# Transformer decoder layer: two attention stages and a feed-forward network

A Trainium2 kernel in raw Bass, and a series of changes to it. Each change is traced through the code, then its result is given.

The attention part runs 32 units of four heads, 16 for self attention and 16 for masked cross attention, and a feed-forward part over 16 chunks of the hidden dimension follows. In each unit PE forms scores once for their maxima, VectorE reduces them into `m_cols`, and `transpose_max` turns the result into rows 96 to 99 of an M bank in PSUM. Those rows are copied below the queries in `stackQ`, where rows of a negated identity in `stackK` make the second score matmul subtract the maximum before ScalarE's `Exp`. Many fp32 operands are split into high and low float32r parts, mostly with ScalarE writing the high part (VectorE for `hidH`) and VectorE or GpSimd the low part. PE, ScalarE, VectorE and SP each walk their own list, sorted by place (`PE_ORDER`, `ACT_ORDER`, `DVE_ORDER`, `SP_ORDER`), and counting semaphores such as `g_done`, `m_copied`, `p_ready` and `stored` order the engines over shared banks and buffers.

## The inputs

The reference program's inputs, by name, type and shape:

~~~text
x: float32 [4, 512, 512]
ctx_512: float32 [4, 1601, 128]
L0_attn_wq: float32 [512, 512]
L0_attn_bq: float32 [512]
L0_attn_wk: float32 [512, 512]
L0_attn_bk: float32 [512]
L0_attn_wv: float32 [512, 512]
L0_attn_bv: float32 [512]
L0_attn_wo: float32 [512, 512]
L0_attn_bo: float32 [512]
L0_xattn_Wq: float32 [512, 512]
L0_xattn_Wkv_expand: float32 [1024, 128]
L0_xattn_Wout: float32 [512, 512]
L0_ffn_proj1: float32 [2048, 512]
L0_ffn_proj1_bias: float32 [2048]
L0_ffn_proj2: float32 [512, 2048]
L0_ffn_proj2_bias: float32 [512]
L0_ffn_gate_w: float32 [512, 8]
~~~

## The kernel

This version passes the check below. Parts that the changes do not touch are left out, as marked.

~~~python
from contextlib import ExitStack
import concourse.bass as bass
from concourse import mybir
F32 = mybir.dt.float32
F32R = mybir.dt.float32r
BF16 = mybir.dt.bfloat16
ALU = mybir.AluOpType
ACT = mybir.ActivationFunctionType
AX = mybir.AxisListType
P = 128
BATCH = 4
SEQ = 512
DIM = 512
HEAD = 32
LATENT = 128
HIDDEN = 2048
KT = DIM // P
GROUPS = 4
HPG = 4
SELF, CROSS = 0, 1
WQ, WK, WV, WO = range(4)
WKV2, WO2, WQ2 = 0, 1, 2
CTX_SLICE = 2
CHUNKS = HIDDEN // P
CHUNK = 2 * DIM
CHUNK_ORDER = [6, 7, 4, 5, 0, 1, 2, 3] + list(range(8, CHUNKS))
STACK = 3 * HEAD
SCALE = float(HEAD) ** -0.5
EPS = 1e-5
MASKED = -1e30
LOWEST = -3e38
EARLY = 6
FIRST_UPS = 4
CHUNKS_AHEAD = EARLY - FIRST_UPS
SMALL = 5
DMA = 16
UNITS = 2 * BATCH * GROUPS
FIRST_CROSS = BATCH * GROUPS
LAST = 2 * BATCH - 1
STORED = 2 * DMA
def layer_of(u):
    return CROSS if u >= FIRST_CROSS else SELF
def queries(u, k):
    return k * P if layer_of(u) == CROSS else 0
def keys(u, q):
    return (q + 1) * P if layer_of(u) == CROSS else SEQ
T_FILLS = {SELF: [(k, h, 1) for k in range(KT) for h in range(HPG)],
           CROSS: [(k, h, heads) for k, heads in ((0, 1), (1, 1), (2, 2), (3, 4)) for h in range(0, HPG, heads)]}
S_FILLS = {SELF: [(q, h, 1) for h in range(HPG) for q in range(KT)],
           CROSS: [(q, h, heads) for q, heads in ((0, 4), (1, 2), (2, 1), (3, 1)) for h in range(0, HPG, heads)]}
def fills_before(u):
    cross = max(u - FIRST_CROSS, 0)
    return (u - cross) * len(T_FILLS[SELF]) + cross * len(T_FILLS[CROSS])
def fills_until(u, k, h):
    return fills_before(u) + 1 + [k == a and first <= h < first + heads
                                  for a, first, heads in T_FILLS[layer_of(u)]].index(True)
HALF = SEQ // 2
def stack_loads(u):
    if u < 2:
        return [], [(0, 0, SEQ), (1, 0, SEQ)]
    if layer_of(u - 2) == SELF:
        return [(1, 0, HALF)], [(0, 0, SEQ), (1, HALF, HALF)]
    return [(0, 0, HALF), (1, 0, HALF)], [(0, HALF, HALF), (1, HALF, HALF)]
def stacked(u, late):
    return 2 * DMA * sum(len(stack_loads(a)[late]) for a in range(u % 2, u + 1, 2))
ADD_HEADS = {SELF: 1, CROSS: 2}
def adds_before(u):
    cross = max(u - FIRST_CROSS, 0)
    return (u - cross) * 2 * HPG + cross * (HPG + HPG // ADD_HEADS[CROSS])
def adds_until(u, k, h):
    return adds_before(u) + (h + 1 if k == 1 else HPG + h // ADD_HEADS[layer_of(u)] + 1)
BANKS = 8
FREED = dict(T=0.11, S=0.83, M=2.33, G=1.3, R=4.16, O=5.65)
FIRST_PIECES, AFTER_TURN = ((0.75, 16.95), 3)
RAW_PLACES = ((0, 0.01, 5.17, 11.56), (14.3, 22.85), (31.55,), (3.64, 24.47, 17.66, 13.33), (13.15,))
TAIL = 1
FIRST_RAW = 12
CONSTS = 11
CHUNK_PLACES = [(25, (2.12, 13.03)), (26, (5.91, 10.57)), (28, (6.61, 7.41)), (28, (13.83, 14.58)), (29, (10.94, 19.45)), (30, (9.47, 16.47))]
PLACES = {
# ... lines 81 to 145 left out
FILL = {
# ... lines 147 to 155 left out
PARTIAL = ((30, 7.12, 0), (30, 8.89, 1), (31, 9.81, 2))
def spread(items, first, last):
    step = (last - first) / max(len(items), 1)
    return [(first + (i + 0.5) * step, item) for i, item in enumerate(items)]
def bent(items, first, middle, last):
    half = len(items) // 2
    return spread(items[:half], first, middle) + spread(items[half:], middle, last)
def first_order():
    pieces = [(what, which, k) for what, which in (("V", 2), ("V", 3), ("Q", 2), ("K", 2)) for k in range(KT)]
    work = spread(pieces[:-AFTER_TURN], *FIRST_PIECES) + [(19.0, item) for item in pieces[-AFTER_TURN:]]
    work = [(place, *item) for place, item in work] + [(17.0, "turn", 0, 0)]
    work += [(float(j), "max", j, 0) for j in range(len(S_FILLS[SELF]))]
    return sorted(work, key=lambda item: item[0])
def pe_order(u):
# ... lines 170 to 188 left out
    work += [(place + t, "partial", t, piece) for unit, place, piece in PARTIAL if unit == u for t in (0, 1)]
    work.append((body + 2.0, "sums", 0, 0))
    fill = []
    for use in FILL[layer_of(u)][g]:
# ... lines 193 to 213 left out
def pieces_of(what, which):
    cross = which >= BATCH if what == "V" else layer_of(which) == CROSS
    return 1 if cross and what != "Q" else KT
def use_of(u, what, which, piece):
    b = u // GROUPS
    if what in ("Q", "K"):
        return (what, which), piece == 0, piece == pieces_of(what, which) - 1
    if what == "V":
        return (what, b + 1, which), piece == 0, piece == pieces_of(what, b + 1) - 1
    if what == "Wo":
        return (what, b - 1, which), piece == 0, piece == GROUPS - 1
    if what == "xT":
        return (what, b + 1, which), True, True
    return None, False, False
PROLOGUE = [("xT", 0, t) for t in range(KT)] + [("Q", 0), ("K", 0), ("V", 0, 0), ("V", 0, 1), ("Q", 1), ("K", 1)]
EPILOGUE = [("Wo", LAST, t) for t in range(KT)]
PE_ORDER = {u: pe_order(u) for u in range(-1, UNITS)}
def act_order(u):
    places = PLACES[layer_of(u)][u % GROUPS]
    work = []
    for place, what, which, piece in PE_ORDER[u]:
        _, _, last = use_of(u, what, which, piece)
        if what in ("scores", "turn"):
            work.append((place, what, which))
        elif last and what in ("Q", "K", "xT"):
            work.append((place + 0.2, what, which))
        if what == "xT":
            work.append((place - (2.5 if which < 2 else 1.5), "norm", which))
    if u > 0:
        work.append((places["output"], "output", u - 1))
    return sorted(work, key=lambda item: item[0])
def dve_order(u):
    b, g = divmod(u, GROUPS)
    places = PLACES[layer_of(u)][g]
    work = []
    for place, what, which, piece in PE_ORDER[u]:
        _, _, last = use_of(u, what, which, piece)
        if what == "max":
            work.append((place, what, which))
        elif what == "sums" and u == UNITS - 1:
            work.append((place + 0.2, "divide", u))
        elif last:
            work.append((place + (0.9 if what in ("Q", "K", "xT") else 0.3), what, which))
    if u > 0:
        work.append((places["divide"], "divide", u - 1))
    if u >= 0 and g == GROUPS - 1 and b < LAST:
        work += [(places["stats"] + t * 0.1, "stats", t) for t in range(KT)] + [(places["stats"] + 0.5, "moments", 0)]
    return sorted(work, key=lambda item: item[0])
def sp_order(u):
    work = []
    for place, what, which, piece in PE_ORDER[u]:
        if what == "scores" and T_FILLS[layer_of(u)][which][:2] == (1, HPG - 1):
            work.append((place + 0.2, "load", False))
        elif what == "scores" and which == len(T_FILLS[layer_of(u)]) - 1:
            work.append((place + 0.2, "load", True))
        elif what in ("Q", "K") and use_of(u, what, which, piece)[2]:
            work.append((place + 1.5, what, 0))
    return sorted(work, key=lambda item: item[0])
SP_ORDER = {u: sp_order(u) for u in range(UNITS - 2)}
ACT_ORDER = {u: act_order(u) for u in range(-1, UNITS)}
DVE_ORDER = {u: dve_order(u) for u in range(-1, UNITS)}
def bank_uses():
    full = PROLOGUE + [use_of(u, *item[1:])[0] for u in range(-1, UNITS) for item in PE_ORDER[u]
                       if use_of(u, *item[1:])[2]] + EPILOGUE
    done = PROLOGUE + [use_of(u, *item[1:], 0)[0] for u in range(-1, UNITS) for item in DVE_ORDER[u]
                       if use_of(u, *item[1:], 0)[0] is not None] + EPILOGUE
    high = PROLOGUE + [use_of(u, *item[1:], 0)[0] for u in range(-1, UNITS) for item in ACT_ORDER[u]
                       if use_of(u, *item[1:], 0)[0] is not None]
    high = [name for name in high if name[0] in ("xT", "Q", "K")]
    assert len(full) == len(done) == len(set(full)) and set(full) == set(done)
    return full, {n: i for i, n in enumerate(full)}, {n: i for i, n in enumerate(done)}, {n: i + 1 for i, n in enumerate(high)}
USES, FULL, DONE, HIGHS = bank_uses()
def last_of(what, b):
    last = max(((what, b, t) for t in range(KT)), key=lambda name: FULL[name])
    assert DONE[last] == max(DONE[what, b, t] for t in range(KT))
    return last
def fill_of(u, what, which, piece):
    if what == "scores":
        return ("T", u, which), True, True
    if what == "max":
        return ("S", u + 1, which), True, True
    if what == "turn":
        return ("M", which), True, True
    if what == "values":
# ... lines 298 to 305 left out
def bank_fills():
# ... lines 307 to 310 left out
    bank, before, user, opened, free = {}, {}, {}, set(), {n: (-9, n) for n in range(BANKS)}
    for u, place, name, opens, closes in fills:
        if opens:
            n = min((free[n], n) for n in free if n not in opened)[1]
# ... lines 315 to 330 left out
BANK, BEFORE, ACC_BANKS, F_BANKS, H_BANKS, H_BEFORE = bank_fills()
def decoder_layer(nc, x, ctxT, wT, bq, bk, bv, bo, wq2T, wkv2T, wo2T, p1T, b1, p2T, b2, out, scratch):
# ... lines 333 to 335 left out
    with ctx:
        def sem(name):
            return ctx.enter_context(nc.semaphore(name))
        def sb(name, shape, dt, scope=ctx):
            return scope.enter_context(nc.sbuf_tensor(name, shape, dt))
# ... lines 341 to 360 left out
        bkc = sb("bkc", [P, GROUPS], F32)
        m_cols = sb("m_cols", [P, KT, STACK + HPG], F32)
        V_odd = sb("V_odd", [P, KT, DIM], F32)
        oTH_more = sb("oTH_more", [P, SEQ], F32R)
        oTL_more = sb("oTL_more", [P, SEQ], F32R)
        attn = ExitStack()
        WH = sb("WH", [P, 4, KT, DIM], F32R, attn)
        stackQ = sb("stackQ", [P, 2, HPG, SEQ], F32R, attn)
        stackK = sb("stackK", [P, 2, HPG, SEQ], F32R, attn)
        WL = sb("WL", [P, 4, KT, DIM], F32R, attn)
        PT = sb("PT", [P, 8, SEQ], F32, attn)
# ... lines 372 to 374 left out
        V = sb("V", [P, KT, DIM], F32, attn)
        P_sum = sb("P_sum", [P, HPG, SEQ], F32, attn)
        attn.close()
        ffn = ExitStack()
        FH = sb("FH", [P, CHUNKS, CHUNK], F32R, ffn)
        FL = sb("FL", [P, CHUNKS, CHUNK], F32R, ffn)
# ... lines 381 to 386 left out
        ffn.close()
        oT = P_sum[:, HPG - 1, :]
        bv_b, bo_b = raw[:, 0:DIM], raw[:, DIM:CHUNK]
        stH, stL = (stage[:, 0, :], stage[:, 2, :]), (stage[:, 1, :], stage[:, 3, :])
        PS = ctx.enter_context(nc.psum_tensor("PS", [P, 8, 512], F32))
# ... lines 392 to 401 left out
        raw_loaded = [sem("raw_loaded0"), sem("raw_loaded1")]
        raw_high = sem("raw_high")
        raw_split = sem("raw_split")
        spare_done = sem("spare_done")
        stats_done = sem("stats_done")
        mv_done = sem("mv_done")
        veps_done = sem("veps_done")
        rstd_done = sem("rstd_done")
        shift_done = sem("shift_done")
        xn_done = sem("xn_done")
        bo_added = sem("bo_added")
        g_full = sem("g_full")
        g_high = sem("g_high")
        g_done = sem("g_done")
        stack_early = [sem("stack_early0"), sem("stack_early1")]
        stack_late = [sem("stack_late0"), sem("stack_late1")]
        m_full = sem("m_full")
        m_copied = sem("m_copied")
        s_full = sem("s_full")
        s_done = sem("s_done")
        t_full = sem("t_full")
        p_ready = sem("p_ready")
        p_used = sem("p_used")
        p_added = sem("p_added")
        zeroed = sem("zeroed")
        r_done = sem("r_done")
        o_done = sem("o_done")
        oH_done = sem("oH_done")
        oL_done = sem("oL_done")
        fw_loaded = [sem("fw_loaded0"), sem("fw_loaded1")]
        fwH_ready = sem("fwH_ready")
        fw_ready = sem("fw_ready")
        f_full = sem("f_full")
        f_high = sem("f_high")
        f_done = sem("f_done")
        h_full = sem("h_full")
        h_gelu = sem("h_gelu")
# ... lines 439 to 445 left out
        def G(name):
            return PS[:, BANK[name], :]
        def xn(b, t):
            if not isinstance(b, int) or b > 2 * BATCH:
                return xnf[:, t % 2, :]
            return P_sum[:, t, :] if b == 0 else PT[:, t % 2, :]
        def values_of(b):
            return V_odd if b % 2 else V
        def oH(u):
            return oTH_more[:, :] if u % 5 == 4 else oTH[:, u % 5, :]
        def oL(u):
            return oTL_more[:, :] if u % 5 == 4 else oTL[:, u % 5, :]
        def F(t):
            return PS[:, F_BANKS[t % 2], :]
        def residual(row):
            return x_res[:, bass.ds(row, 1), :].rearrange("p o n -> p (o n)")
        def row_of(b):
            return b % BATCH * KT
        def H(b, i):
            first = isinstance(b, int) and b == 0 and i < FIRST_UPS
            return PS[:, BANK["H", i] if first else H_BANKS[i % 2], :]
        def fraw(i):
            return (raw, raw2)[i % 2][:, :]
        def ctx_slice(j):
            return CTX_SLICE + j % 2
        def half(n):
            return raw[:, n % 2 * DIM:n % 2 * DIM + DIM]
        def chunk_sources(j):
            return [(KT, p1T.rearrange("(k p) n -> p k n", p=P)[:, :, j * P:(j + 1) * P]), (None, p2T[j * P:(j + 1) * P, :])]
        def pieces(buf, split):
            return buf.rearrange("p (k n) -> p k n", k=split) if split else buf
        Q_LAST, K_LAST = ("Q", FIRST_CROSS - 1), ("K", FIRST_CROSS - 1)
        RAW = []
        def weight(unit, place, src, m, k, last):
            RAW.append((unit, place, None, src, WH[:, m, k, :], WL[:, m, k, :], last))
        for k in range(KT):
            weight(FIRST_RAW, RAW_PLACES[0][k], wq2T[k * P:(k + 1) * P, :], WQ2, k, last_of("V", BATCH - 1))
        for k in range(2):
            weight(FIRST_RAW, RAW_PLACES[1][k], wkv2T[:, k * DIM:(k + 1) * DIM], WKV2, k, Q_LAST)
        CTX = {0: len(RAW)}
# ... lines 486 to 492 left out
        FIRST_CHUNK = len(RAW)
# ... lines 494 to 500 left out
        RAW_TOTAL = len(RAW)
        assert RAW == sorted(RAW, key=lambda entry: entry[:2])
        def raws_of(u, first=0.0, last=99.0):
            return [n for n in range(RAW_TOTAL) if RAW[n][0] == u and first <= RAW[n][1] < last]
        block = ctx.enter_context(nc.Block())
        @block.sync
        def _(sp):
# ... lines 508 to 513 left out
            def store_parts(u, is_k):
                sp.wait_ge(g_done, DONE["QK"[is_k], u] + 1)
                if u >= 2:
                    sp.wait_ge(stack_late[u % 2], stacked(u - 2, True))
                    if stacked(u - 2, False):
                        sp.wait_ge(stack_early[u % 2], stacked(u - 2, False))
                for part in range(2):
                    sp.dma_start(scratch[int(is_k), u % 2, part],
                                 stage[:, 2 * is_k + part, :].bitcast(F32)).then_inc(stored[int(is_k)], DMA)
            def load_stacks(u, late):
                par = u % 2
                if u >= 2:
                    sp.wait_ge(t_full, fills_before(u - 1) if late else fills_until(u - 2, 1, HPG - 1))
                for is_k, first, n in stack_loads(u)[late]:
                    sp.wait_ge(stored[is_k], (u + 1) * STORED)
# ... lines 529 to 568 left out
        def _(pool):
# ... lines 570 to 600 left out
            def add_bo(b, t):
                pool.wait_ge(xn_done, b * KT + (t + 1))
                tile = residual(b * KT + t)
                pool.tensor_tensor(tile, tile, bo_b, ALU.add).then_inc(bo_added, 1)
            def load_raw(n):
                if n >= 2:
                    pool.wait_ge(raw_split, n - 1)
                _, _, split, src, _, _, _ = RAW[n]
                pool.dma_start(pieces(half(n), split), src).then_inc(raw_loaded[n % 2], DMA)
            def low_raw(n):
                _, _, _, _, high, low, _ = RAW[n]
                pool.wait_ge(raw_high, n + 1)
                pool.tensor_tensor(low, half(n), high.bitcast(F32), ALU.subtract).then_inc(raw_split, 1)
                if n + 2 < RAW_TOTAL:
                    load_raw(n + 2)
            def low_output(u):
                pool.wait_ge(oH_done, u + 1)
                pool.tensor_tensor(oL(u), oT[:, :], oH(u).bitcast(F32),
                                   ALU.subtract).then_inc(oL_done, 1)
            def add_probabilities(u, k, h):
# ... lines 621 to 626 left out
                else:
                    if h == 0:
                        pool.wait_ge(p_added, adds_until(u, 1, HPG - 1))
                    q0 = queries(u, k)
                    sums = P_sum[:, h:h + heads, q0:SEQ]
# ... lines 632 to 669 left out
            def ffn_norm(b):
                root(b + 2 * BATCH)
                for t in range(KT):
                    pool.wait_ge(xn_done, b * KT + (2 * BATCH * KT + t + 1))
                    tile = residual(b * KT + t)
                    pool.tensor_tensor(tile, tile, b2_b[:, :], ALU.add).then_inc(b2_added, 1)
# ... lines 676 to 682 left out
        def _(act):
            for dst, src in ((bqc[:, :], bq), (bkc[:, :], bk), (bv_b, bv), (bo_b, bo), (b1c[:, :], b1)):
                act.dma_start(dst, src).then_inc(small_loaded, DMA)
            def high_weight(m, buf):
                act.wait_ge(w_loaded[m], DMA)
                for k in range(KT):
                    nc.scalar.activation(WH[:, m, k, :], buf[:, k, :], ACT.Copy).then_inc(wH_ready, 1)
            def normed(b, t):
                if t == 0:
                    act.wait_ge(shift_done, 2 * b)
                    u = (b - 1) * GROUPS
                    act.wait_ge(p_used, KT * u + 3)
                    act.wait_ge(p_added, adds_until(u, 2, 1))
                if t >= 2:
                    act.wait_ge(g_full, FULL["xT", b, t - 2] + 1)
                nc.scalar.activation(xn(b, t), residual(row_of(b) + t), ACT.Identity, bias=shift[:, t:t + 1],
                                     scale=rstd[:, t:t + 1]).then_inc(xn_done, 1)
            def high_xT(b, t):
                name = "xT", b, t
                act.wait_ge(g_full, FULL[name] + 1)
                nc.scalar.activation(xTH[:, :, t * P:(t + 1) * P],
                                     G(name).rearrange("p (k n) -> p k n", k=KT), ACT.Copy).then_inc(g_high, 1)
            def high_QK(u, is_k):
                name = "QK"[is_k], u
                act.wait_ge(g_full, FULL[name] + 1)
                if u:
                    act.wait_ge(stored[int(is_k)], u * STORED)
                if layer_of(u) == SELF:
                    bias = (bkc if is_k else bqc)[:, u % GROUPS:u % GROUPS + 1]
                    nc.scalar.activation(stH[is_k], G(name), ACT.Identity, bias=bias).then_inc(g_high, 1)
                else:
                    nc.scalar.activation(stH[is_k], G(name), ACT.Copy).then_inc(g_high, 1)
            def high_output(u):
                b, g = divmod(u, GROUPS)
                act.wait_ge(o_done, u + 1)
                if g == 1 and b:
                    act.wait_ge(g_full, FULL[last_of("Wo", b - 1)] + 1)
                nc.scalar.activation(oH(u), oT[:, :], ACT.Copy).then_inc(oH_done, 1)
            def high_raw(n):
                _, _, _, _, high, _, last = RAW[n]
                act.wait_ge(g_full, FULL[last] + 1)
                act.wait_ge(raw_loaded[n % 2], DMA * (n // 2 + 1))
                nc.scalar.activation(high, half(n), ACT.Copy).then_inc(raw_high, 1)
            def copy_max(u):
                act.wait_ge(m_full, u + 1)
                rows = PS[STACK:STACK + HPG, BANK["M", u], :].unsqueeze(1).broadcast_to([HPG, 2, SEQ])
                for h in (0, 2):
                    nc.scalar.activation(stackQ[STACK:STACK + HPG, u % 2, h:h + 2, :], rows, ACT.Copy).then_inc(m_copied, 1)
            def exponentials(u, i):
                k, h, heads = T_FILLS[layer_of(u)][i]
                if h == 0 and (u or k >= 2):
                    act.wait_ge(p_used, KT * u + k - 1)
                if k == 2:
                    act.wait_ge(p_added, adds_until(u, 1, h + heads - 1))
                elif k == 0 and u:
                    act.wait_ge(p_added, adds_until(u - 1, 2, h + heads - 1))
                n = fills_before(u) + i
                act.wait_ge(t_full, n + 1)
                q0, slot = queries(u, k), (4 * k + h) % 8
                width = SEQ - q0
                nc.scalar.activation(PT[:, slot:slot + heads, q0:SEQ],
                                     PS[:, BANK["T", u, i], 0:heads * width].rearrange("p (h n) -> p h n", h=heads),
                                     ACT.Exp, scale=SCALE).then_inc(p_ready, 1)
            high_xT(0, 0)
            high_xT(0, 1)
            high_weight(WQ, PT[:, 0:4, :])
# ... lines 749 to 757 left out
            for par in range(2):
                rows = ident[STACK:STACK + HPG, STACK:STACK + HPG].unsqueeze(2).broadcast_to([HPG, HPG, SEQ])
                nc.scalar.activation(stackK[STACK:STACK + HPG, par, :, :], rows, ACT.Copy, scale=-1.0).then_inc(rows_ready, 1)
            high_QK(1, False)
            high_QK(1, True)
            for u in range(-1, UNITS):
# ... lines 764 to 767 left out
                for _, what, which in sorted(ACT_ORDER[u] + raws, key=lambda item: item[0]):
# ... lines 769 to 772 left out
                    elif what == "raw":
                        high_raw(which)
                    elif what == "turn":
                        copy_max(which)
                    elif what == "norm":
# ... lines 778 to 782 left out
            def high_fT(b, t):
                act.wait_ge(f_full, b * KT + (t - (KT - 1)))
                nc.scalar.activation(xTH[:, :, t * P:(t + 1) * P],
                                     F(t).rearrange("p (k n) -> p k n", k=KT), ACT.Copy).then_inc(f_high, 1)
            def gelu(b, i):
                act.wait_ge(h_full, b * CHUNKS + (i + 1))
                if not (isinstance(b, int) and b == 0 and i < 2):
                    act.wait_ge(h_ready, b * CHUNKS + (i - 1))
                j = CHUNK_ORDER[i]
                nc.scalar.activation(hid[:, i % 2, :], H(b, i), ACT.Gelu,
                                     bias=b1c[:, j:j + 1]).then_inc(h_gelu, 1)
            def high_chunk(i):
                act.wait_ge(fw_loaded[i % 2], DMA * 2 * ((i - EARLY) // 2 + 1))
                nc.scalar.activation(FH[:, CHUNK_ORDER[i], :], fraw(i), ACT.Copy).then_inc(fwH_ready, 1)
            for i in range(CHUNKS):
                if i == 2:
# ... lines 799 to 810 left out
                    high_fT(b + 1, t)
            for i in range(CHUNKS):
                gelu(BATCH - 1, i)
        @block.tensor
        def _(pe):
            def product(dst, wH, wL, mH, mL, first, last):
                nc.tensor.matmul(dst, wH, mH, start=first, stop=False)
                nc.tensor.matmul(dst, wH, mL, start=False, stop=False)
                return nc.tensor.matmul(dst, wL, mH, start=False, stop=last)
            def free_bank(name):
                if name is None:
                    return
                kind = name[0]
                if kind == "T":
                    pe.wait_ge(p_ready, fills_before(name[1]) + name[2] + 1)
                elif kind == "S":
                    pe.wait_ge(s_done, fills_before(name[1]) + name[2] + 1)
                elif kind == "M":
                    pe.wait_ge(m_copied, 2 * (name[1] + 1))
                elif kind == "R":
                    pe.wait_ge(r_done, name[1] + 1)
                elif kind == "O":
                    pe.wait_ge(o_done, name[1] + 1)
                else:
                    pe.wait_ge(g_done, DONE[name] + 1)
            def take_bank(name):
                free_bank(BEFORE[name])
            def transpose_x(b, t):
                name = "xT", b, t
                take_bank(name)
                pe.wait_ge(xn_done, b * KT + (t + 1))
                for k in range(KT):
                    mm = nc.tensor.transpose(G(name)[:, k * P:(k + 1) * P], xn(b, t)[:, k * P:(k + 1) * P], ident[:, :])
                mm.then_inc(g_full, 1)
            def project_QK(u, is_k, pieces=range(KT)):
                name = "QK"[is_k], u
                b, g = divmod(u, GROUPS)
# ... lines 848 to 869 left out
            def project_V(b, t, pieces=range(KT)):
                name = "V", b, t
                rows = slice(t * P, (t + 1) * P)
                if 0 in pieces:
                    take_bank(name)
                if b >= BATCH:
                    at = ctx_slice(b - BATCH)
                    product(G(name), WH[:, WKV2, at, rows], WL[:, WKV2, at, rows],
                            WH[:, WKV2, 1, :], WL[:, WKV2, 1, :], True, True).then_inc(g_full, 1)
                    return
                for k in pieces:
                    mm = product(G(name), xTH[:, k, rows], xTL[:, k, rows], WH[:, WV, k, :], WL[:, WV, k, :],
                                 k == 0, k == KT - 1)
                if KT - 1 in pieces:
                    mm.then_inc(g_full, 1)
            def project_out(b, t, pieces=range(GROUPS)):
                name = "Wo", b, t
                rows = slice(t * P, (t + 1) * P)
                m = WO if b < BATCH else WO2
                if 0 in pieces:
# ... lines 890 to 894 left out
                for g in pieces:
                    if t == 0 and b == LAST:
                        pe.wait_ge(oL_done, b * GROUPS + g + 1)
                    u = b * GROUPS + g
                    mm = product(G(name), oH(u)[:, rows], oL(u)[:, rows], WH[:, m, g, :], WL[:, m, g, :],
                                 g == 0, g == GROUPS - 1)
                if GROUPS - 1 in pieces:
                    mm.then_inc(g_full, 1)
            def scores_for_max(u, i):
                par = u % 2
                q, h, heads = S_FILLS[layer_of(u)][i]
                early = u >= 2 and layer_of(u - 2) == CROSS
                if i == 0 and u >= 2:
                    pe.wait_ge(stack_early[par], stacked(u, False))
                if i == (S_FILLS[layer_of(u)].index((2, 0, 1)) if early else 0):
                    pe.wait_ge(stack_late[par], stacked(u, True))
                take_bank(("S", u, i))
                n = keys(u, q)
                dst = PS[:, BANK["S", u, i], 0:heads * n].rearrange("p (h n) -> p h n", h=heads)
                for a in range(heads):
                    mm = nc.tensor.matmul(dst[:, a, :], stackQ[0:STACK, par, h + a, q * P:(q + 1) * P],
                                          stackK[0:STACK, par, h + a, 0:n], start=a == 0, stop=a == heads - 1)
                mm.then_inc(s_full, 1)
            def scores(u, i):
                par = u % 2
                k, h, heads = T_FILLS[layer_of(u)][i]
                if k == 0 and h == 0:
                    pe.wait_ge(m_copied, 2 * u + 1)
                if k == 0 and h == 2:
                    pe.wait_ge(m_copied, 2 * u + 2)
                take_bank(("T", u, i))
                q0 = queries(u, k)
                n = SEQ - q0
                dst = PS[:, BANK["T", u, i], 0:heads * n].rearrange("p (h n) -> p h n", h=heads)
                cross = layer_of(u) == CROSS
                for a in range(heads):
                    mm = nc.tensor.matmul(dst[:, a, :], stackK[0:STACK + HPG, par, h + a, k * P:(k + 1) * P],
                                          stackQ[0:STACK + HPG, par, h + a, q0:SEQ], start=a == 0, stop=not cross)
                if cross:
                    mm = nc.tensor.matmul(dst[:, :, 0:P], identb[:, :],
                                          mask_kq[:, :].unsqueeze(1).broadcast_to([P, heads, P]), start=False, stop=True)
                mm.then_inc(t_full, 1)
            def transpose_max(u):
                pe.wait_ge(s_done, fills_before(u + 1))
                take_bank(("M", u))
                for q in range(KT):
                    mm = nc.tensor.transpose(PS[0:STACK + HPG, BANK["M", u], q * P:(q + 1) * P], m_cols[:, q, :], ident[:, :])
                mm.then_inc(m_full, 1)
            def four_heads(dst, q0, lhs, rhs, first, last):
                for h in range(HPG):
                    mm = nc.tensor.matmul(PS[h * HEAD:(h + 1) * HEAD, dst, q0:SEQ], lhs(h), rhs(h),
                                          start=first, stop=last)
                return mm
            def weigh_values(u, k):
# ... lines 949 to 951 left out
                if k == 0:
                    take_bank(("O", u))
                pe.wait_ge(p_ready, fills_until(u, k, HPG - 1))
                q0 = queries(u, k)
                mm = four_heads(BANK["O", u], q0, lambda h: values_of(b)[:, k, (g * HPG + h) * HEAD:(g * HPG + h + 1) * HEAD],
                                lambda h: PT[:, (4 * k + h) % 8, q0:SEQ], k == 0, k == KT - 1)
                if k < KT - 1:
                    mm.then_inc(p_used, 1)
            def sum_rows(u):
                q0 = queries(u, KT - 1)
                pe.wait_ge(p_added, adds_before(u + 1))
                take_bank(("R", u))
                four_heads(BANK["R", u], 0, lambda h: ones[:, :], lambda h: P_sum[:, h, :], True, False)
                four_heads(BANK["R", u], q0, lambda h: ones[:, :], lambda h: PT[:, 4 + h, q0:SEQ],
                           False, True).then_inc(p_used, 1)
            def transpose_f(b, t):
                if isinstance(b, int) and b == 1 and t < 2:
                    pe.wait_ge(g_done, DONE["Wo", LAST, KT - 1] + 1)
                else:
                    pe.wait_ge(f_done, b * KT + (t - 1 - KT))
                pe.wait_ge(xn_done, b * KT + (2 * BATCH * KT + t + 1))
                for k in range(KT):
                    mm = nc.tensor.transpose(F(t)[:, k * P:(k + 1) * P], xnf[:, t % 2, k * P:(k + 1) * P], ident[:, :])
                mm.then_inc(f_full, 1)
# ... lines 976 to 1074 left out
        def _(dve):
            def low_weight(m, buf, k):
                dve.wait_ge(wH_ready, m * KT + k + 1)
                nc.vector.tensor_tensor(WL[:, m, k, :], buf[:, k, :], WH[:, m, k, :].bitcast(F32),
                                        ALU.subtract).then_inc(w_ready, 1)
            def norm_stats(t, first_row):
                nc.vector.bn_stats(stats[:, t, :], residual(first_row + t)).then_inc(stats_done, 1)
            def norm_aggregate(b):
                dve.wait_ge(stats_done, b * KT + KT)
                nc.vector.memset(spare[:, :], 0.0).then_inc(spare_done, 1)
                for t in range(KT):
                    nc.vector.bn_aggr(mv[:, t, :], stats[:, t, :]).then_inc(mv_done, 1)
            def norm_moments(b, first_row):
                for t in range(KT):
                    norm_stats(t, first_row)
                norm_aggregate(b)
            def first_moments():
                for t in range(KT):
                    if t % 2 == 0:
                        dve.wait_ge(x_loaded[t // 2], DMA)
                    norm_stats(t, 0)
                norm_aggregate(0)
            def normed(b, t, first_row):
                if t == 0:
                    dve.wait_ge(rstd_done, b + 1)
                nc.vector.tensor_scalar(xn(b, t), residual(first_row + t), mv[:, t, 0:1], rstd[:, t:t + 1],
                                        ALU.subtract, ALU.mult).then_inc(xn_done, 1)
            def low_xT(b, t):
                name = "xT", b, t
                dve.wait_ge(g_high, HIGHS[name])
                nc.vector.tensor_tensor(xTL[:, :, t * P:(t + 1) * P], G(name).rearrange("p (k n) -> p k n", k=KT),
                                        xTH[:, :, t * P:(t + 1) * P].bitcast(F32), ALU.subtract).then_inc(g_done, 1)
            def low_QK(u, is_k):
                name = "QK"[is_k], u
                dve.wait_ge(g_high, HIGHS[name])
                if layer_of(u) == SELF:
                    bias = (bkc if is_k else bqc)[:, u % GROUPS:u % GROUPS + 1]
                    nc.vector.scalar_tensor_tensor(out=stL[is_k], in0=G(name), scalar=bias, in1=stH[is_k].bitcast(F32),
                                                   op0=ALU.add, op1=ALU.subtract).then_inc(g_done, 1)
                else:
                    nc.vector.tensor_tensor(stL[is_k], G(name), stH[is_k].bitcast(F32), ALU.subtract).then_inc(g_done, 1)
            def take_V(b, t):
                name = "V", b, t
                dve.wait_ge(g_full, FULL[name] + 1)
                if b < BATCH:
                    nc.vector.tensor_tensor(values_of(b)[:, t, :], G(name), bv_b, ALU.add).then_inc(g_done, 1)
                else:
                    nc.vector.tensor_copy(values_of(b)[:, t, :], G(name)).then_inc(g_done, 1)
            def add_residual(b, t):
                name = "Wo", b, t
                dve.wait_ge(g_full, FULL[name] + 1)
                if b < BATCH:
                    dve.wait_ge(bo_added, b * KT + (t + 1))
                tile = residual(row_of(b) + t)
                nc.vector.tensor_tensor(tile, tile, G(name), ALU.add).then_inc(g_done, 1)
            def maximum(u, i):
                q, h, heads = S_FILLS[layer_of(u)][i]
                m = fills_before(u) + i
                n = keys(u, q)
                dve.wait_ge(s_full, m + 1)
                bank = PS[:, BANK["S", u, i], 0:heads * n].rearrange("p (h n) -> p h n", h=heads)
                if layer_of(u) == SELF:
                    nc.vector.tensor_reduce(m_cols[:, q, STACK + h:STACK + h + heads], bank, AX.X, ALU.max).then_inc(s_done, 1)
                else:
                    if u == FIRST_CROSS and i == 0:
                        dve.wait_ge(consts, CONSTS)
                    for a in range(heads):
                        top = nc.vector.tensor_tensor_reduce(bank[:, a, :], bank[:, a, :], mask_qk[:, SEQ - n:SEQ], 1.0, LOWEST,
                                                             ALU.add, ALU.max, m_cols[:, q, STACK + h + a:STACK + h + a + 1])
                    top.then_inc(s_done, 1)
            def divide(u):
                dve.wait_ge(p_used, KT * (u + 1))
                if u:
                    dve.wait_ge(oL_done, u)
                nc.vector.reciprocal(oT[:, :], PS[:, BANK["R", u], :]).then_inc(r_done, 1)
                dve.wait_ge(r_done, u + 1)
                nc.vector.tensor_tensor(oT[:, :], PS[:, BANK["O", u], :], oT[:, :], ALU.mult).then_inc(o_done, 1)
            def in_unit(u):
                b = u // GROUPS
                for _, what, which in DVE_ORDER[u]:
                    if what == "max":
                        maximum(u + 1, which)
                    elif what == "divide":
                        divide(which)
                    elif what == "stats":
                        if b + 2 < BATCH:
                            dve.wait_ge(x_rest_loaded[b + 1], DMA)
                        norm_stats(which, row_of(b + 2))
                    elif what == "moments":
                        norm_aggregate(b + 2)
                    elif what == "xT":
                        low_xT(b + 1, which)
                    elif what == "V":
                        take_V(b + 1, which)
                    elif what == "Wo":
                        add_residual(b - 1, which)
                    else:
                        low_QK(which, what == "K")
            first_moments()
            for t in range(KT):
                normed(0, t, 0)
# ... lines 1176 to 1182 left out
            for k in range(KT):
                low_weight(WK, PT[:, 4:8, :], k)
            dve.wait_ge(small_loaded, DMA * SMALL)
            for k in (0, 1):
                low_weight(WV, V_odd, k)
# ... lines 1188 to 1198 left out
            for u in range(UNITS):
                if u == 0:
                    dve.wait_ge(x_rest_loaded[0], DMA)
                    norm_moments(1, row_of(1))
                in_unit(u)
            def low_chunk(i):
                dve.wait_ge(fwH_ready, i + 1 - EARLY)
                j = CHUNK_ORDER[i]
                nc.vector.tensor_tensor(FL[:, j, :], fraw(i), FH[:, j, :].bitcast(F32),
                                        ALU.subtract).then_inc(fw_ready, 1)
            def low_fT(b, t):
                dve.wait_ge(f_high, b * KT + (t + 1 - KT))
                nc.vector.tensor_tensor(xTL[:, :, t * P:(t + 1) * P], F(t).rearrange("p (k n) -> p k n", k=KT),
                                        xTH[:, :, t * P:(t + 1) * P].bitcast(F32), ALU.subtract).then_inc(f_done, 1)
            def split_hidden(b, i):
                dve.wait_ge(h_gelu, b * CHUNKS + (i + 1))
                if not (isinstance(b, int) and b == 0 and i < 2):
                    dve.wait_ge(h_used, b * CHUNKS + (i - 1))
                nc.vector.tensor_copy(hidH[:, i % 2, :], hid[:, i % 2, :]).then_inc(h_high, 1)
                dve.wait_ge(h_high, b * CHUNKS + (i + 1))
                nc.vector.tensor_tensor(hidL[:, i % 2, :], hid[:, i % 2, :], hidH[:, i % 2, :].bitcast(F32),
                                        ALU.subtract).then_inc(h_ready, 1)
            def norm_first(b):
                for t in (0, 1):
                    normed(b + 2 * BATCH, t, b * KT)
            def norm_transposed(b):
                for t in range(KT):
                    low_fT(b, t)
                    if t < 2:
                        normed(b + 2 * BATCH, t + 2, b * KT)
            def take_out(b):
                dve.wait_ge(h_used, b * CHUNKS + CHUNKS)
                for t in range(KT):
                    dve.wait_ge(b2_added, b * KT + (t + 1))
                    tile = residual(b * KT + t)
                    nc.vector.tensor_tensor(tile, tile, PS[:, ACC_BANKS[t], :], ALU.add).then_inc(y_done, 1)
            def ffn_batch(b, first, last):
                for i in range(CHUNKS):
# ... lines 1237 to 1253 left out
_WEIGHTS = ("L0_attn_wq", "L0_attn_wk", "L0_attn_wv", "L0_attn_wo")
def kernel(**inputs):
    import numpy as np
    import concourse.bacc as bacc
    from concourse.bass_utils import run_bass_kernel_spmd
    def rows(name):
        return np.ascontiguousarray(np.broadcast_to(np.asarray(inputs[name]), (P, DIM)))
    def columns(name):
        return np.ascontiguousarray(np.asarray(inputs[name]).reshape(-1, P).T)
    def turned(name):
        return np.ascontiguousarray(np.swapaxes(np.asarray(inputs[name]), -1, -2))
    heads = np.arange(DIM).reshape(GROUPS, HPG, HEAD).transpose(0, 2, 1).reshape(-1)
    def interleaved(a):
        a = np.array(a)
        a[..., :DIM] = a[..., heads]
        return a
# ... lines 1270 to 1287 left out
    args = [nc.dram_tensor(n, a.shape, mybir.dt.from_np(a.dtype), kind="ExternalInput").ap() for n, a in arrays.items()]
    out = nc.dram_tensor("out", (BATCH, SEQ, DIM), F32, kind="ExternalOutput").ap()
    scratch = nc.dram_tensor("scratch", (2, 2, 2, HEAD, HPG, SEQ), F32, kind="Internal").ap()
# ... lines 1291 to 1294 left out
~~~

## The check

Each version is built for the chip and then run in the instruction-level simulator with its race detector on. The run must end, and the outputs must be finite and agree with the reference within bounds. A version can fail by a data race (a PSUM bank conflict among them), a semaphore race, a deadlock, NaN or inf, wrong values, a read of memory that it has not written, or a refusal by the build. The simulator fills memory that was never written with NaN and refuses most reads of bytes that still belong to an earlier tile.

## Change 1, to the kernel above

This one passes the check and is taken as given; some later changes start from it.

~~~diff
--- before.py
+++ after.py
@@ -826,7 +826,7 @@
                 elif kind == "S":
                     pe.wait_ge(s_done, fills_before(name[1]) + name[2] + 1)
                 elif kind == "M":
-                    pe.wait_ge(m_copied, 2 * (name[1] + 1))
+                    pe.wait_ge(m_copied, name[1] + 1)
                 elif kind == "R":
                     pe.wait_ge(r_done, name[1] + 1)
                 elif kind == "O":
~~~

## Change 2, to the kernel above

~~~diff
--- before.py
+++ after.py
@@ -248,6 +248,8 @@
     work = []
     for place, what, which, piece in PE_ORDER[u]:
         _, _, last = use_of(u, what, which, piece)
+        if what == "turn":
+            work.append((place + 0.1, what, which))
         if what == "max":
             work.append((place, what, which))
         elif what == "sums" and u == UNITS - 1:
~~~

The change adds a "turn" entry to `dve_order` for each turn in `PE_ORDER`, placed 0.1 after the PE's turn, and leaves `in_unit` as it was. Two things are to be checked: whether the branch of `in_unit` that receives "turn" does work that belongs at that point, and whether the increments of `g_done` still agree with the positions in `DONE` that other engines wait for.

`in_unit` tests for "max", "divide", "stats", "moments", "xT", "V" and "Wo", and hands everything else to `low_QK(which, what == "K")`. A "turn" entry therefore runs `low_QK(which, False)`. In `first_order` 13 pieces are spread from 0.75 to 16.95, so Q 2 closes near 15.1 and its VectorE entry stands near 16.0; turn 0 stands at 17.1, next in the list. Both calls write `stL[0]`, slot 1 of `stage`.

A regular rewrite of that slot waits for a `g_high` that follows `stored`, which follows the earlier write's `g_done`. The new call waits for `HIGHS["Q", 0]` = 5, already passed when `low_QK(2, False)` waited for 9. No semaphore wait orders the second write after the first, and Q 2's low part is overwritten: a data race.

For the counts, `use_of` returns None for "turn", so `DONE` skips it: Q 2 is 12 and K 2 is 13. The extra increment brings `g_done` to 14 early, releasing `store_parts(2, True)`. That second fault comes later, since the increment fires only when the racing write completes.

Verdict: it fails with a data race.

Result: the version failed with a data race.

~~~text
RaceCondition: Single-core race (core 0)
WRITE(stage) without proper synchronization with prior op WRITE(stage) which is DVE instruction #58, but this WRITE is only synchronized with DVE instructions through #50.
Prior Instruction I-10297 : DVE TensorScalarPtr wait:S[g_high]>=9 out=[dt.float32r@stage_set+512:[[2048, 128], [1, 512]]] in=[dt.float32@PS_set+1024:[[4096, 128], [1, 512]], dt.float32@bqc_set+2:[[4, 128], [1, 1]], dt.float32@stage_set:[[2048, 128], [1, 512]]] op0=AluOpType.add reverse0=False op1=AluOpType.subtract reverse1=False apply_transpose=False is_tensor_scalar_addr=False is_scalar_tensor_tensor=True is_tensor_tensor_scan=False negate_second_output=False  update:S[g_done]++1
[cut]
~~~

## Change 3, on top of change 1

~~~diff
--- before.py
+++ after.py
@@ -248,6 +248,8 @@
     work = []
     for place, what, which, piece in PE_ORDER[u]:
         _, _, last = use_of(u, what, which, piece)
+        if what == "turn":
+            work.append((place + 0.1, what, which))
         if what == "max":
             work.append((place, what, which))
         elif what == "sums" and u == UNITS - 1:
@@ -417,6 +419,7 @@
         stack_late = [sem("stack_late0"), sem("stack_late1")]
         m_full = sem("m_full")
         m_copied = sem("m_copied")
+        m_copied_too = sem("m_copied_too")
         s_full = sem("s_full")
         s_done = sem("s_done")
         t_full = sem("t_full")
@@ -726,8 +729,7 @@
             def copy_max(u):
                 act.wait_ge(m_full, u + 1)
                 rows = PS[STACK:STACK + HPG, BANK["M", u], :].unsqueeze(1).broadcast_to([HPG, 2, SEQ])
-                for h in (0, 2):
-                    nc.scalar.activation(stackQ[STACK:STACK + HPG, u % 2, h:h + 2, :], rows, ACT.Copy).then_inc(m_copied, 1)
+                nc.scalar.activation(stackQ[STACK:STACK + HPG, u % 2, 0:2, :], rows, ACT.Copy).then_inc(m_copied, 1)
             def exponentials(u, i):
                 k, h, heads = T_FILLS[layer_of(u)][i]
                 if h == 0 and (u or k >= 2):
@@ -827,6 +829,7 @@
                     pe.wait_ge(s_done, fills_before(name[1]) + name[2] + 1)
                 elif kind == "M":
                     pe.wait_ge(m_copied, name[1] + 1)
+                    pe.wait_ge(m_copied_too, name[1] + 1)
                 elif kind == "R":
                     pe.wait_ge(r_done, name[1] + 1)
                 elif kind == "O":
@@ -919,9 +922,9 @@
                 par = u % 2
                 k, h, heads = T_FILLS[layer_of(u)][i]
                 if k == 0 and h == 0:
-                    pe.wait_ge(m_copied, 2 * u + 1)
+                    pe.wait_ge(m_copied, u + 1)
                 if k == 0 and h == 2:
-                    pe.wait_ge(m_copied, 2 * u + 2)
+                    pe.wait_ge(m_copied_too, u + 1)
                 take_bank(("T", u, i))
                 q0 = queries(u, k)
                 n = SEQ - q0
@@ -1142,6 +1145,10 @@
                         top = nc.vector.tensor_tensor_reduce(bank[:, a, :], bank[:, a, :], mask_qk[:, SEQ - n:SEQ], 1.0, LOWEST,
                                                              ALU.add, ALU.max, m_cols[:, q, STACK + h + a:STACK + h + a + 1])
                     top.then_inc(s_done, 1)
+            def copy_max_too(u):
+                dve.wait_ge(m_full, u + 1)
+                rows = PS[STACK:STACK + HPG, BANK["M", u], :].unsqueeze(1).broadcast_to([HPG, 2, SEQ])
+                nc.vector.tensor_copy(stackQ[STACK:STACK + HPG, u % 2, 2:4, :], rows).then_inc(m_copied_too, 1)
             def divide(u):
                 dve.wait_ge(p_used, KT * (u + 1))
                 if u:
@@ -1154,6 +1161,8 @@
                 for _, what, which in DVE_ORDER[u]:
                     if what == "max":
                         maximum(u + 1, which)
+                    elif what == "turn":
+                        copy_max_too(which)
                     elif what == "divide":
                         divide(which)
                     elif what == "stats":
~~~

ScalarE now copies the maxima from the M bank into heads 0 and 1 of `stackQ` only, and VectorE's new `copy_max_too` copies them into heads 2 and 3, counted by `m_copied_too`. Two things are to be checked: whether ScalarE and VectorE never access the bank `BANK["M", u]` at the same time, and whether every `scores` matmul on heads 2 and 3 follows `copy_max_too`.

`transpose_max(u)` fills rows 0 to 99 of the M bank, with the maxima in rows 96 to 99, and raises `m_full` to u + 1. On ScalarE `copy_max(u)` waits with `act.wait_ge(m_full, u + 1)`; on VectorE `copy_max_too(u)` waits with `dve.wait_ge(m_full, u + 1)`. Both then read `PS[STACK:STACK + HPG, BANK["M", u], :]`. One increment releases both, and neither waits for the other's `m_copied` or `m_copied_too`. Places 17.0 and 17.1 of turn 0 only sort two separate queues.

So at u = 0 both engines may stream from one bank in the quadrant of partitions 96 to 127. The Trainium skill's PSUM page says that two engines on the same bank and quadrant at once collide, two reads included, and that the hardware does not arbitrate. Disjoint heads in `stackQ` do not separate the reads.

In `scores`, both layers' `T_FILLS` begin with heads 0, 1, 2 at k = 0, so the `m_copied_too` wait for u + 1 stands at index 2, ahead of every fill on heads 2 and 3. That place holds; the unordered bank reads are a data race.

Verdict: it fails with a data race.

Result: the version failed with a data race.

~~~text
PsumBankConflict: PSUM bank conflict (core 0): Activation READ(PS) and the earlier DVE READ(PS) both use PSUM bank 0, partitions 96-127, and nothing orders them: the earlier instruction is DVE instruction #59 and engine Activation is only synchronized with DVE instructions through #57. Two engines may not access one 2048-byte PSUM bank within the same 32-partition quadrant at the same time, reads included and whether or not their bytes overlap (here partitions 96-99 on DVE and 96-99 on Activation): the bank is one single-ported RAM per partition and the hardware does not arbitrate. On trn2 the NEFF runs to completion and NRT reports TRAINIUM_NC_ERROR_TYPE_PSUM_COLLISION (NRT_EXEC_COMPLETED_WITH_ERR, code 1004), a colliding read can return corrupted data and a colliding Activation or DVE write is mostly dropped; measured for every pairing of a PE write, an Activation read or write and a DVE read or write in one block, clean across quadrants and across banks. Order the two with a semaphore wait, or put them on different banks. (neuron-cc's scheduler fences such pairs, in a pass concourse does not run; Tile serializes the accesses to each PSUM bank.)
[cut]
~~~

## Change 4, on top of change 1

This one passes the check and is taken as given; later changes start from it.

~~~diff
--- before.py
+++ after.py
@@ -248,6 +248,8 @@
     work = []
     for place, what, which, piece in PE_ORDER[u]:
         _, _, last = use_of(u, what, which, piece)
+        if what == "turn":
+            work.append((place + 0.1, what, which))
         if what == "max":
             work.append((place, what, which))
         elif what == "sums" and u == UNITS - 1:
@@ -417,6 +419,7 @@
         stack_late = [sem("stack_late0"), sem("stack_late1")]
         m_full = sem("m_full")
         m_copied = sem("m_copied")
+        m_copied_too = sem("m_copied_too")
         s_full = sem("s_full")
         s_done = sem("s_done")
         t_full = sem("t_full")
@@ -726,8 +729,7 @@
             def copy_max(u):
                 act.wait_ge(m_full, u + 1)
                 rows = PS[STACK:STACK + HPG, BANK["M", u], :].unsqueeze(1).broadcast_to([HPG, 2, SEQ])
-                for h in (0, 2):
-                    nc.scalar.activation(stackQ[STACK:STACK + HPG, u % 2, h:h + 2, :], rows, ACT.Copy).then_inc(m_copied, 1)
+                nc.scalar.activation(stackQ[STACK:STACK + HPG, u % 2, 0:2, :], rows, ACT.Copy).then_inc(m_copied, 1)
             def exponentials(u, i):
                 k, h, heads = T_FILLS[layer_of(u)][i]
                 if h == 0 and (u or k >= 2):
@@ -827,6 +829,7 @@
                     pe.wait_ge(s_done, fills_before(name[1]) + name[2] + 1)
                 elif kind == "M":
                     pe.wait_ge(m_copied, name[1] + 1)
+                    pe.wait_ge(m_copied_too, name[1] + 1)
                 elif kind == "R":
                     pe.wait_ge(r_done, name[1] + 1)
                 elif kind == "O":
@@ -919,9 +922,9 @@
                 par = u % 2
                 k, h, heads = T_FILLS[layer_of(u)][i]
                 if k == 0 and h == 0:
-                    pe.wait_ge(m_copied, 2 * u + 1)
+                    pe.wait_ge(m_copied, u + 1)
                 if k == 0 and h == 2:
-                    pe.wait_ge(m_copied, 2 * u + 2)
+                    pe.wait_ge(m_copied_too, u + 1)
                 take_bank(("T", u, i))
                 q0 = queries(u, k)
                 n = SEQ - q0
@@ -1142,6 +1145,10 @@
                         top = nc.vector.tensor_tensor_reduce(bank[:, a, :], bank[:, a, :], mask_qk[:, SEQ - n:SEQ], 1.0, LOWEST,
                                                              ALU.add, ALU.max, m_cols[:, q, STACK + h + a:STACK + h + a + 1])
                     top.then_inc(s_done, 1)
+            def copy_max_too(u):
+                dve.wait_ge(m_copied, u + 1)
+                nc.vector.tensor_copy(stackQ[STACK:STACK + HPG, u % 2, 2:4, :],
+                                      stackQ[STACK:STACK + HPG, u % 2, 0:2, :]).then_inc(m_copied_too, 1)
             def divide(u):
                 dve.wait_ge(p_used, KT * (u + 1))
                 if u:
@@ -1154,6 +1161,8 @@
                 for _, what, which in DVE_ORDER[u]:
                     if what == "max":
                         maximum(u + 1, which)
+                    elif what == "turn":
+                        copy_max_too(which)
                     elif what == "divide":
                         divide(which)
                     elif what == "stats":
~~~

## Change 5, on top of change 4

~~~diff
--- before.py
+++ after.py
@@ -249,7 +249,7 @@
     for place, what, which, piece in PE_ORDER[u]:
         _, _, last = use_of(u, what, which, piece)
         if what == "turn":
-            work.append((place + 0.1, what, which))
+            work.append((place + 0.8, what, which))
         if what == "max":
             work.append((place, what, which))
         elif what == "sums" and u == UNITS - 1:
@@ -829,7 +829,6 @@
                     pe.wait_ge(s_done, fills_before(name[1]) + name[2] + 1)
                 elif kind == "M":
                     pe.wait_ge(m_copied, name[1] + 1)
-                    pe.wait_ge(m_copied_too, name[1] + 1)
                 elif kind == "R":
                     pe.wait_ge(r_done, name[1] + 1)
                 elif kind == "O":
~~~

The change moves `copy_max_too` later in VectorE's order, from 0.1 to 0.8 after the turn, and drops the `m_copied_too` wait from the freeing of an M bank. Two things are to be checked: whether `m_copied` alone covers every read of `BANK["M", u]`, and whether no VectorE entry now ahead of `copy_max_too` needs PE work queued behind the `m_copied_too` wait in `scores`.

`copy_max(u)` is one activation that reads `BANK["M", u]` and raises `m_copied` by 1, in unit order. `copy_max_too(u)` reads `stackQ[STACK:STACK + HPG, u % 2, 0:2, :]` in SBUF and touches no PSUM. So `m_copied` at `name[1] + 1` means that the bank's only reader has finished, and the dropped wait guarded nothing in the bank.

Turn u stands in the list of unit u - 1, as turn 0 does in `first_order`. Entries passed between 0.1 and 0.8 come from `PE_ORDER[u - 1]`, or are `divide(u - 2)`, which needs `p_used` and `oL_done` from older units, or statistics. The one PE wait left on `m_copied_too` is in `scores` of unit u at k = 0, h = 2, behind all that work. Entries still behind `copy_max_too` are a subset of those in the version it starts from, so its `m_copied` wait holds up nothing new.

The source rows are rewritten by `copy_max(u + 2)`, after `transpose_max(u + 2)`, which PE issues after that `scores` wait for u + 1. Every order that these buffers need remains.

Verdict: it passes the check.

Result: the version passed the check.
